# A change to a kernel

A Trainium2 kernel in raw Bass. Each change is traced through the code before it is run; then its result is given, and at the end why.

## The kernel

This version passes the check below. Lines that stand in the diff are not repeated here, as marked.

~~~python
import concourse.bass as bass
# ... lines 2 to 7 stand in the diff
ACT = mybir.ActivationFunctionType
AX = mybir.AxisListType
class Tile:
    def __init__(self, loop, ahead):
        self.loop, self.ahead = loop, ahead
    def __add__(self, n):
        return Tile(self.loop, self.ahead + n)
    def __sub__(self, n):
        return Tile(self.loop, self.ahead - n)
    def times(self, each, more=0):
        if isinstance(self.loop, int):
            return (self.loop + self.ahead) * each + more
        return self.loop * each + (self.ahead * each + more)
    def odd(self):
        return (self.loop + self.ahead) % 2
    def below(self, n):
        return isinstance(self.loop, int) and self.loop + self.ahead < n
def afm_tower(nc, gnn, ids, tables, w1, b1, w2, b2, w3, attn_w, attn_b, out):
    P = 128
    B, D = gnn.shape
    F = len(tables)
    T = B // P
    K = (F - 1) // 2
    FX = F + K
    PAIRS = K * F
    HALF = PAIRS // 2
    GROUPS = 4
# ... lines 35 to 58 stand in the diff
            return ctx.enter_context(nc.sbuf_tensor(name, shape, dt))
        def pb(name, shape):
            return ctx.enter_context(nc.psum_tensor(name, shape, FP32))
        def sem(name):
            return ctx.enter_context(nc.semaphore(name))
        ids_all = sb("ids_all", [P, T, F], I32)
        ids_now = sb("ids_now", [P, F], I32)
        ids_seen = sb("ids_seen", [P, 1], I32)
# ... lines 67 to 92 stand in the diff
        neg_max = sb("neg_max", [P, 1])
# ... lines 94 to 104 stand in the diff
        s_ids_now = sem("ids_now_copied")
        s_gather = sem("rows_gathered")
        s_store = sem("rows_stored")
        s_fields = sem("fields_loaded")
        s_small = sem("small_inputs_loaded")
        s_weights = sem("mlp_weights_loaded")
        s_const = sem("constants_made")
        s_zero = sem("dve_zeros_made")
        s_setup_t = sem("setup_transposed")
# ... lines 114 to 119 stand in the diff
        s_max = sem("max_ready")
        s_exp = sem("exp_ready")
        s_inv = sem("softmax_chain")
        s_attn = sem("attn_rows_ready")
        s_filled = {k: sem(f"{k}_filled") for k in ("attn_t", "fields", "mlp", "x_t")}
        s_emptied = {k: sem(f"{k}_emptied") for k in ("attn_t", "fields", "mlp", "x_t")}
        s_weighted = sem("weighted_ready")
# ... lines 127 to 133 stand in the diff
            with eng.Fori(0, T - 2) as loop:
                body(Tile(loop, 1), True, True)
            body(Tile(0, T - 1), True, False)
        @block.sync
        def _(sp):
            sp.dma_start(ids_all[:], ids.rearrange("(t p) f -> p t f", p=P)).then_inc(s_ids, 16)
            sp.dma_start(attn_w_rows, attn_w).then_inc(s_small, 16)
            sp.dma_start(gnn_rows, gnn.rearrange("(t p) a -> p t a", p=P)).then_inc(s_small, 16)
            sp.dma_start(attn_b_sb[:], attn_b.rearrange("(a n) -> a n", n=1), allow_slow_non_contiguous=True).then_inc(s_small, 16)
            sp.dma_start(w1_sb[:], w1.rearrange("(k p) n -> p k n", p=P)).then_inc(s_weights, 16)
            sp.dma_start(w2_sb[:], w2.rearrange("(k p) n -> p k n", p=P)).then_inc(s_weights, 16)
            sp.dma_start(w3_sb[:], w3.rearrange("(k p) n -> p (k n)", p=P), allow_slow_non_contiguous=True).then_inc(s_weights, 16)
            sp.dma_start(b1_sb[:], b1.rearrange("(m p) -> p m", p=P), allow_slow_non_contiguous=True).then_inc(s_weights, 16)
# ... lines 147 to 182 stand in the diff
                pool.wait_ge(s_ids_now, t.times(2, 1))
                nc.gpsimd.tensor_tensor(ids_seen[:], ids_now[:, 0:1], ids_now[:, 1:2], ALU.add).then_inc(s_ids_now, 1)
                for f in range(F):
                    nc.gpsimd.indirect_dma_start(
                        out=x_rows[:, f, :], out_offset=None, in_=tables[f],
                        in_offset=bass.IndirectOffsetOnAxis(ap=ids_now[:, f:f + 1], axis=0),
                    ).then_inc(s_gather, 16)
            pool.wait_ge(s_ids, 16)
            gather(Tile(0, 0), first=True)
            nc.gpsimd.memset(ident[:], 1.0).then_inc(s_const, 1)
            pool.wait_ge(s_const, 1)
            nc.gpsimd.affine_select(out=ident[:], in_=ident[:], compare_op=ALU.is_equal, fill=0.0, base=0,
                                    pattern=[[-1, P]], channel_multiplier=1).then_inc(s_const, 1)
            pool.wait_ge(s_const, 2)
            with pool.Fori(0, T - 1) as loop:
                gather(Tile(loop, 1))
        @block.scalar
        def _(act):
            def relus(t, s, j):
                act.wait_ge(s_hidden, t.times(P, s * GROUPS + j + 1))
# ... lines 203 to 210 stand in the diff
                nc.scalar.activation(dst, scores_v, ACT.Exp, bias=neg_max[:, 0:1],
# ... lines 212 to 252 stand in the diff
                part, sample, field = lo.ap
                lo = bass.AP(tensor=lo.tensor, offset=lo.offset, ap=[part, sample, [0, K], field])
                hi = x[:, :, 1:1 + F]
# ... lines 256 to 261 stand in the diff
                src = gnn_t[:, bass.ds(t.times(P), P)].rearrange("a (g s) -> a g s", g=GROUPS)
                nc.vector.tensor_scalar(dst, src, 1.0, None, ALU.mult).then_inc(s_blocks, 1)
            def row_max(t):
                dve.wait_ge(s_red, (t + 1).times(STEPS))
                nc.vector.tensor_reduce(neg_max[:, 0:1], scores_v, AX.XY, ALU.max, negate=True)\
                    .then_inc(s_max, 1)
            def attn(t):
                dve.wait_ge(s_exp, t.times(1, 1))
                nc.vector.reciprocal(inv_sum[:, 0:1], exp_sum[:, 0:1]).then_inc(s_inv, 1)
                dve.wait_ge(s_inv, t.times(2, 1))
                nc.vector.tensor_scalar(inv_par[:], parity[:], inv_sum[:, 0:1], None, ALU.mult)\
                    .then_inc(s_inv, 1)
                dve.wait_ge(s_inv, t.times(2, 2))
                for q in ODD:
                    first = attn_rows[:, q * FX + 1:q * FX + 2]
                    dst = bass.AP(tensor=first.tensor, offset=first.offset,
                                  ap=[first.ap[0], [1, K], [2 * FX + 1, F]])
# ... lines 279 to 370 stand in the diff
                    pe.wait_ge(s_exp, t.times(1))
                for h in range(2):
                    nc.tensor.matmul(scores[:, h, 0:HALF], zeros[:, 0:P], zeros[:], start=True, stop=False,
                                     skip_group_check=True)
            def reduce_step(t, s):
                if s == 0:
                    open_scores(t)
                    pe.wait_ge(s_blocks, t.times(1, 1))
                pe.wait_ge(s_fm, t.times(P, (s + 1) * GROUPS))
                for h in range(2):
                    for j in range(GROUPS):
                        at = j * PAIRS + h * HALF
                        last = nc.tensor.matmul(scores[32 * j:32 * j + 32, h, 0:HALF], gnn_blocks[:, j, s, :],
                                                fm[:, s % 2, at:at + HALF], start=False, stop=s == STEPS - 1,
# ... lines 385 to 483 stand in the diff
    from concourse import mybir as _mybir
    from concourse.bass_utils import run_bass_kernel_spmd as _run
    nc = _bacc.Bacc("TRN2", target_bir_lowering=False, num_devices=1)
    arrays = {}
    def given(name):
        a = _np.ascontiguousarray(inputs[name])
        arrays[f"in_{name}"] = a
        return nc.dram_tensor(f"in_{name}", a.shape, _mybir.dt.from_np(a.dtype), kind="ExternalInput").ap()
    fields = inputs["ids"].shape[1]
    args = [given("r_gnn_feature"), given("ids"), [given(f"tbl_{f}") for f in range(fields)]]
    args += [given(n) for n in ("W_top1", "b_top1", "W_top2", "b_top2", "W_top3", "L0_rec_attn_W", "L0_rec_attn_b")]
    out = nc.dram_tensor("out_y", (inputs["ids"].shape[0], 1), FP32, kind="ExternalOutput").ap()
    afm_tower(nc, *args, out)
    r = _run(nc, [arrays], core_ids=[0])
    return r.results[0]["out_y"]
~~~

## The check

Each version is built for the chip and then run in the instruction-level simulator with its race detector on. The run must end, and the outputs must be finite and agree with the reference within bounds. A version can fail by a data race, a semaphore race, a deadlock, NaN or inf, wrong values, a read of memory that it has not written, or a refusal by the build. The simulator fills memory that was never written with NaN and refuses most reads of bytes that still belong to an earlier tile.

## Change 1, to the kernel above

~~~diff
--- before.py
+++ after.py
@@ -2,6 +2,7 @@
 from concourse import mybir
 from contextlib import ExitStack
 FP32 = mybir.dt.float32
+FP32R = mybir.dt.float32r
 BF16 = mybir.dt.bfloat16
 I32 = mybir.dt.int32
 ALU = mybir.AluOpType
@@ -35,24 +36,32 @@
     STEPS = P // GROUPS
     H1, H2 = w1.shape[1], w2.shape[1]
     K1, M1, K2, M2 = w1.shape[0] // P, H1 // P, H2 and H1 // P, H2 // P
+    NATIVE = 1
+    SPLIT = GROUPS - NATIVE
     FB = 4
-    FCH = -(-F // FB)
-    YS = 8
+    FU = 2 * FB
+    FUNITS = -(-F // FU)
+    YB = 8
+    YS = 2 * YB
     YR = P // YS
+    FIELD_BUFS = 3
     ODD = range(2)
     jobs = {s: [] for s in range(STEPS)}
-    for c in range(FCH):
-        jobs[2 + c // 2].append(("attn_t", c))
-        jobs[STEPS - 3 - FCH + c].append(("x_t", c))
-    for r in range(YR):
-        jobs[7 + r // 2].append(("fields", r))
+    for c in range(FUNITS):
+        jobs[2 + c].append(("attn_t", c))
+        jobs[STEPS - 5 - FUNITS + c].append(("x_t", c))
+    for n in range(YR):
+        jobs[2 + FUNITS + n].append(("fields", n))
     for n in range(3):
-        jobs[15 + n + (n > 0)].append(("mlp", n))
-    bank_of, n = {}, 0
+        jobs[3 + FUNITS + YR + 2 * n].append(("mlp", n))
+    COUNT = {"attn_t": FUNITS, "fields": YR, "mlp": 3, "x_t": FUNITS}
+    RING = 3
+    units = []
     for s in range(STEPS):
-        for job in jobs[s]:
-            bank_of[job] = n % 2
-            n += 1
+        if s == STEPS - 1:
+            units += [None] * (-(len(units) + GROUPS) % RING)
+        units += [("sample", s * GROUPS + j) for j in range(GROUPS)] + jobs[s]
+    place = {u: n for n, u in enumerate(units) if u}
     ctx = ExitStack()
     with ctx:
         def sb(name, shape, dt=FP32):
@@ -67,26 +76,30 @@
         x_rows = sb("x_rows", [P, F, D])
         xt = sb("xt", [D, 2, P, FX])
         inner = sb("inner", [D, 2, GROUPS * PAIRS])
+        inner_hi = sb("inner_hi", [D, 2, SPLIT * PAIRS], FP32R)
+        inner_lo = sb("inner_lo", [D, 2, SPLIT * PAIRS], FP32R)
         fm = sb("fm", [P, 2, GROUPS * PAIRS])
         gnn_blocks = sb("gnn_blocks", [P, GROUPS, STEPS, STEPS])
-        x_fields = sb("x_fields", [P, P // 2, D])
+        x_fields = sb("x_fields", [P, FIELD_BUFS, YS // 2, D])
         attn_rows = sb("attn_rows", [P, F * 2 * FX])
         exp_rows = sb("exp_rows", [P, PAIRS])
         attn_t = sb("attn_t", [2 * FX, F, P])
-        weighted = sb("weighted", [D, 2, YS, F])
+        weighted = sb("weighted", [D, YS, F])
         w1_sb = sb("w1_sb", [P, K1, H1])
         w2_sb = sb("w2_sb", [P, K2, H2])
         w3_sb = sb("w3_sb", [P, M2])
         b1_sb = sb("b1_sb", [P, M1])
         b2_sb = sb("b2_sb", [P, M2])
         attn_wt = sb("attn_wt", [D, P])
+        attn_wt_hi = sb("attn_wt_hi", [D, P], FP32R)
+        attn_wt_lo = sb("attn_wt_lo", [D, P], FP32R)
         attn_b_sb = sb("attn_b_sb", [P, 1])
         gnn_t = sb("gnn_t", [P, B])
         pooled = sb("pooled", [D, P])
         pooled100 = sb("pooled100", [D, P])
         h1 = sb("h1", [P, M1, P])
         h2 = sb("h2", [P, M2, P])
-        y_row = sb("y_row", [1, B])
+        y_row = sb("y_row", [1, P])
         ident = sb("ident", [P, P])
         zeros = sb("zeros", [P, HALF], BF16)
         parity = sb("parity", [P, 2])
@@ -94,11 +107,12 @@
         exp_sum = sb("exp_sum", [P, 1])
         inv_sum = sb("inv_sum", [P, 1])
         inv_par = sb("inv_par", [P, 2])
-        gnn_rows = x_fields[:, 0:T, :]
-        attn_w_rows = x_fields[:, T, :]
-        hidden = [pb(f"hidden{i}", [P, 2, 512]) for i in range(2)]
+        gnn_rows = x_fields[:, 0, 0:T, :]
+        attn_w_rows = x_fields[:, 1, 0, :]
+        ring = [pb(f"ring{i}", [P, 2, 512]) for i in range(RING)]
         scores = pb("scores", [P, 2, 512])
-        side = [pb(f"side{i}", [P, 512]) for i in range(2)]
+        def banks(unit):
+            return ring[place[unit] % RING]
         scores_v = scores[:, :, 0:HALF]
         table_rows = nc.dram_tensor("x_dram", (B, F, D), FP32, kind="Internal").ap()
         s_ids = sem("ids_loaded")
@@ -114,6 +128,8 @@
         s_setup = sem("setup_copied")
         s_blocks = sem("gnn_blocks_written")
         s_inner = sem("inner_ready")
+        s_hi = sem("inner_hi_ready")
+        s_lo = sem("inner_lo_ready")
         s_hidden = sem("hidden_ready")
         s_fm = sem("fm_ready")
         s_red = sem("step_reduced")
@@ -127,7 +143,13 @@
         s_pooled = sem("pooled_summed")
         s_pooled100 = sem("pooled_scaled")
         s_out = sem("out_stored")
-        COUNT = {"attn_t": FCH, "fields": YR, "mlp": 3, "x_t": FCH}
+        def taken_out(t, unit):
+            kind, n = unit
+            if kind == "sample":
+                return s_fm, t.times(P, n + 1)
+            if kind == "fields":
+                return s_weighted, t.times(YR, n + 1)
+            return s_emptied[kind], t.times(COUNT[kind], n + 1)
         block = ctx.enter_context(nc.Block())
         def tiles(eng, body):
             body(Tile(0, 0), False, True)
@@ -147,36 +169,44 @@
             sp.dma_start(b2_sb[:], b2.rearrange("(m p) -> p m", p=P), allow_slow_non_contiguous=True).then_inc(s_weights, 16)
             def store_rows(t):
                 sp.wait_ge(s_gather, t.times(16 * F, 16 * F))
-                sp.wait_ge(s_small, 48)
                 sp.dma_start(table_rows[bass.ds(t.times(P), P), :, :], x_rows[:]).then_inc(s_store, 16)
-            def load_fields(t, first=False):
-                sp.wait_ge(s_store, t.times(16, 16))
-                if first:
-                    sp.wait_ge(s_setup, 3)
-                else:
-                    sp.wait_ge(s_filled["mlp"], t.times(3, -2))
-                rows = table_rows[bass.ds(t.times(P), P), :, :].rearrange("(s q) f d -> q f s d", q=2)
+            def load_fields(t, r):
+                rows = table_rows[bass.ds(t.times(P, r * YS), YS), :, :].rearrange("(s q) f d -> q f s d", q=2)
+                to = x_fields[:, (r + YR * 0) % FIELD_BUFS, :, :]
                 for q in ODD:
-                    sp.dma_start(x_fields[q * FX:q * FX + F], rows[q]).then_inc(s_fields, 16)
-                    sp.dma_start(x_fields[q * FX + F:(q + 1) * FX], rows[q, 0:K]).then_inc(s_fields, 16)
+                    sp.dma_start(to[q * FX:q * FX + F], rows[q]).then_inc(s_fields, 16)
+                    sp.dma_start(to[q * FX + F:(q + 1) * FX], rows[q, 0:K]).then_inc(s_fields, 16)
+            def after(t, store):
+                for r in range(YR):
+                    if r == 0:
+                        sp.wait_ge(s_store, t.times(16, 16))
+                    if r < FIELD_BUFS and not t.below(1):
+                        last = [n for n in range(YR) if n % FIELD_BUFS == r][-1]
+                        sp.wait_ge(s_filled["fields"], t.times(YR, last + 1 - YR))
+                    if r >= FIELD_BUFS:
+                        sp.wait_ge(s_filled["fields"], t.times(YR, r - FIELD_BUFS + 1))
+                    load_fields(t, r)
+                if store:
+                    store_rows(t + 2)
+                sp.wait_ge(s_emptied["mlp"], t.times(3, 3))
+                sp.dma_start(out[bass.ds(t.times(P), P), :].rearrange("b n -> n b"), y_row[:]).then_inc(s_out, 16)
             store_rows(Tile(0, 0))
-            load_fields(Tile(0, 0), first=True)
             store_rows(Tile(0, 1))
-            with sp.Fori(0, T - 2) as loop:
-                load_fields(Tile(loop, 1))
-                store_rows(Tile(loop, 2))
-            load_fields(Tile(0, T - 1))
-            sp.wait_ge(s_emptied["mlp"], 3 * T)
-            sp.dma_start(out.rearrange("b n -> n b"), y_row[:]).then_inc(s_out, 16)
+            sp.wait_ge(s_setup, 3)
+            after(Tile(0, 0), True)
+            with sp.Fori(0, T - 3) as loop:
+                after(Tile(loop, 1), True)
+            after(Tile(0, T - 2), False)
+            after(Tile(0, T - 1), False)
             sp.wait_ge(s_store, 16 * T)
-            sp.wait_ge(s_out, 16)
+            sp.wait_ge(s_out, 16 * T)
         @block.gpsimd
         def _(pool):
             def gather(t, first=False):
                 if not first:
                     pool.wait_ge(s_ids_now, t.times(2))
                     pool.wait_ge(s_gather, t.times(16 * F))
-                    pool.wait_ge(s_filled["x_t"], t.times(FCH))
+                    pool.wait_ge(s_filled["x_t"], t.times(FUNITS))
                     pool.wait_ge(s_store, t.times(16))
                 nc.gpsimd.tensor_copy(ids_now[:], ids_all[:, bass.ds(t.times(1), 1), :].rearrange("p t f -> p (t f)"))\
                     .then_inc(s_ids_now, 1)
@@ -203,8 +233,13 @@
                 if j == 0 and not (s < 2 and t.below(1)):
                     act.wait_ge(s_red, t.times(STEPS, s - 1))
                 dst = fm[:, s % 2, j * PAIRS:(j + 1) * PAIRS].rearrange("p (h n) -> p h n", h=2)
-                nc.scalar.activation(dst, hidden[j % 2][:, :, 0:HALF], ACT.Relu,
+                nc.scalar.activation(dst, banks(("sample", s * GROUPS + j))[:, :, 0:HALF], ACT.Relu,
                                      bias=attn_b_sb[:, 0:1]).then_inc(s_fm, 1)
+            def round_inner(t, s):
+                act.wait_ge(s_inner, t.times(STEPS, s + 1))
+                if not (t.below(1) and s < 2):
+                    act.wait_ge(s_hidden, t.times(P, (s - 1) * GROUPS))
+                nc.scalar.copy(inner_hi[:, s % 2, :], inner[:, s % 2, NATIVE * PAIRS:]).then_inc(s_hi, 1)
             def exps(t):
                 act.wait_ge(s_max, t.times(1, 1))
                 dst = exp_rows[:].rearrange("p (h n) -> p h n", h=2)
@@ -212,41 +247,65 @@
                                      accum_out=exp_sum[:, 0:1]).then_inc(s_exp, 1)
             def evacuate(t, job):
                 kind, c = job
+                src = banks(job)
+                act.wait_ge(s_filled[kind], t.times(COUNT[kind], c + 1))
+                if kind in ("attn_t", "x_t"):
+                    n = min(FU, F - FU * c)
+                    h = -(-n // FB)
+                    src = src[:, 0:h, 0:min(n, FB) * P].rearrange("p h (f b) -> p (h f) b", b=P)
                 if kind == "attn_t":
-                    n = min(FB, F - FB * c)
-                    act.wait_ge(s_filled[kind], t.times(FCH, c + 1))
-                    nc.scalar.copy(attn_t[:, FB * c:FB * c + n, :],
-                                   side[bank_of[job]][0:2 * FX, 0:n * P].rearrange("p (f b) -> p f b", b=P))\
-                        .then_inc(s_emptied[kind], 1)
+                    last = nc.scalar.copy(attn_t[:, FU * c:FU * c + n, :], src[0:2 * FX])
+                if kind == "x_t":
+                    for at in (0, F)[:1 + (FU * c < K)]:
+                        dst = xt[:, bass.ds(t.odd(), 1), :, at + FU * c:at + FU * c + n]\
+                            .rearrange("d o b f -> d f (o b)")
+                        last = nc.scalar.copy(dst, src)
                 if kind == "mlp" and c < 2:
                     m, b, h = ((M1, b1_sb, h1), (M2, b2_sb, h2))[c]
-                    act.wait_ge(s_filled[kind], t.times(3, c + 1))
                     for i in range(m):
-                        last = nc.scalar.activation(h[:, i, :], side[bank_of[job]][:, i * P:(i + 1) * P],
+                        last = nc.scalar.activation(h[:, i, :], src[:, 0, i * P:(i + 1) * P],
                                                     ACT.Relu, bias=b[:, i:i + 1])
-                    last.then_inc(s_emptied[kind], 1)
+                if kind == "mlp" and c == 2:
+                    if not t.below(1):
+                        act.wait_ge(s_out, t.times(16))
+                    last = nc.scalar.copy(y_row[:], src[0:1, 0, 0:P])
+                last.then_inc(s_emptied[kind], 1)
             def tile(t, before, behind):
                 for s in range(STEPS):
                     relus(t, s, 0)
                     if before and s == 1:
                         exps(t - 1)
-                    if before and s > 0:
-                        for job in jobs[s - 1]:
-                            evacuate(t - 1, job)
                     for j in range(1, GROUPS):
                         relus(t, s, j)
+                    if s < STEPS - 2:
+                        round_inner(t, s + 2)
+                    elif behind:
+                        round_inner(t + 1, s + 2 - STEPS)
+                    for job in jobs[s]:
+                        if job[0] == "x_t" and behind:
+                            evacuate(t + 1, job)
+                        if job[0] in ("attn_t", "mlp") and before:
+                            evacuate(t - 1, job)
             act.wait_ge(s_small, 48)
             act.wait_ge(s_weights, 80)
+            act.wait_ge(s_setup, 3)
+            nc.scalar.copy(attn_wt_hi[:], attn_wt[:]).then_inc(s_setup, 1)
+            for c in range(FUNITS):
+                evacuate(Tile(0, 0), ("x_t", c))
+            for s in range(2):
+                round_inner(Tile(0, 0), s)
             tiles(act, tile)
             exps(Tile(0, T - 1))
             for s in range(STEPS):
                 for job in jobs[s]:
-                    evacuate(Tile(0, T - 1), job)
+                    if job[0] in ("attn_t", "mlp"):
+                        evacuate(Tile(0, T - 1), job)
         @block.vector
         def _(dve):
             def product(t, s):
                 if not (t.below(1) and s < 2):
-                    dve.wait_ge(s_hidden, t.times(P, (s - 1) * GROUPS))
+                    dve.wait_ge(s_hidden, t.times(P, (s - 2) * GROUPS + NATIVE))
+                    dve.wait_ge(s_lo, t.times(STEPS, s - 1))
                 x = xt[:, bass.ds(t.odd(), 1), s:(GROUPS - 1) * STEPS + s + 1:STEPS, :]\
                     .rearrange("d o g f -> d (o g) f")
                 lo = x[:, :, 0:F]
@@ -256,6 +315,10 @@
                 hi = bass.AP(tensor=hi.tensor, offset=hi.offset, ap=[part, sample, [1, K], field])
                 dst = inner[:, s % 2, :].rearrange("d (g k f) -> d g k f", g=GROUPS, k=K)
                 nc.vector.tensor_tensor(dst, lo, hi, ALU.mult).then_inc(s_inner, 1)
+            def rest_of_inner(t, s):
+                dve.wait_ge(s_hi, t.times(STEPS, s + 1))
+                nc.vector.tensor_tensor(inner_lo[:, s % 2, :], inner[:, s % 2, NATIVE * PAIRS:],
+                                        inner_hi[:, s % 2, :].bitcast(FP32), ALU.subtract).then_inc(s_lo, 1)
             def gnn_block(t):
                 b = gnn_blocks[:].rearrange("a g s c -> a g (s c)")
                 dst = b[:, :, 0:(STEPS - 1) * (STEPS + 1) + 1:STEPS + 1]
@@ -279,92 +342,99 @@
                     last = nc.vector.tensor_scalar(dst, exp_rows[:].rearrange("p (k i) -> p k i", k=K),
                                                    inv_par[:, q:q + 1], None, ALU.mult)
                 last.then_inc(s_attn, 1)
-            def evacuate_x(t, c):
-                n = min(FB, F - FB * c)
-                dve.wait_ge(s_filled["x_t"], t.times(FCH, c + 1))
-                src = side[bank_of[("x_t", c)]][:, 0:n * P].rearrange("d (f b) -> d f b", b=P)
-                for at in (0, F)[:1 + (FB * c < K)]:
-                    dst = xt[:, bass.ds(t.odd(), 1), :, at + FB * c:at + FB * c + n]\
-                        .rearrange("d o b f -> d f (o b)")
-                    last = nc.vector.tensor_scalar(dst, src, 1.0, None, ALU.mult)
-                last.then_inc(s_emptied["x_t"], 1)
             def weigh(t, r):
-                w = weighted[:, r % 2, :, :]
                 dve.wait_ge(s_filled["fields"], t.times(YR, r + 1))
-                x = xt[:, bass.ds(t.odd(), 1), YS * r:YS * r + YS, 0:F].rearrange("d o b f -> d (o b) f")
-                y = side[bank_of[("fields", r)]][:, 0:YS * F].rearrange("d (b f) -> d b f", f=F)
+                x = xt[:, bass.ds(t.odd(), 1), YS * r:YS * r + YS, 0:F].rearrange("d o (h b) f -> d (o h) b f", h=2)
+                y = banks(("fields", r))[:, :, 0:YB * F].rearrange("d h (b f) -> d h b f", f=F)
+                w = weighted[:].rearrange("d (h b) f -> d h b f", h=2)
                 nc.vector.tensor_tensor(w, y, x, ALU.mult).then_inc(s_weighted, 1)
-                if r > 0:
-                    dve.wait_ge(s_pooled, t.times(YR, r))
                 dve.wait_ge(s_weighted, t.times(YR, r + 1))
-                nc.vector.tensor_reduce(pooled[:, YS * r:YS * r + YS], w, AX.X, ALU.add)\
+                nc.vector.tensor_reduce(pooled[:, YS * r:YS * r + YS], weighted[:], AX.X, ALU.add)\
                     .then_inc(s_pooled, 1)
+                dve.wait_ge(s_pooled, t.times(YR, r + 1))
                 if r == YR - 1:
-                    dve.wait_ge(s_pooled, t.times(YR, YR))
                     nc.vector.tensor_scalar(pooled100[:], pooled[:], 100.0, None, ALU.mult)\
                         .then_inc(s_pooled100, 1)
-            def evacuate(t, job):
-                kind, c = job
-                if kind == "fields":
-                    weigh(t, c)
-                if kind == "mlp" and c == 2:
-                    dve.wait_ge(s_filled[kind], t.times(3, 3))
-                    nc.vector.tensor_scalar(y_row[0:1, bass.ds(t.times(P), P)], side[bank_of[job]][0:1, 0:P],
-                                            1.0, None, ALU.mult).then_inc(s_emptied[kind], 1)
             def tile(t, before, behind):
                 for s in range(STEPS):
-                    if before and s == 0:
-                        row_max(t - 1)
-                        gnn_block(t)
+                    if s < STEPS - 1:
+                        rest_of_inner(t, s + 1)
+                    elif behind:
+                        rest_of_inner(t + 1, 0)
                     if s < STEPS - 2:
                         product(t, s + 2)
                     elif behind:
                         if s == STEPS - 2:
-                            dve.wait_ge(s_emptied["x_t"], (t + 2).times(FCH))
+                            dve.wait_ge(s_emptied["x_t"], (t + 2).times(FUNITS))
                         product(t + 1, s + 2 - STEPS)
+                    if before and s == 0:
+                        row_max(t - 1)
+                        gnn_block(t)
                     if before and s == 1:
                         attn(t - 1)
                     for job in jobs[s]:
-                        if job[0] == "x_t" and behind:
-                            evacuate_x(t + 1, job[1])
-                        if job[0] != "x_t" and before:
-                            evacuate(t - 1, job)
+                        if job[0] == "fields" and before:
+                            weigh(t - 1, job[1])
             nc.vector.memset(gnn_blocks[:], 0.0).then_inc(s_zero, 1)
             nc.vector.memset(attn_rows[:], 0.0).then_inc(s_zero, 1)
             nc.vector.memset(zeros[:], 0.0).then_inc(s_zero, 1)
             dve.wait_ge(s_const, 2)
             nc.vector.tensor_reduce(parity[:], ident[:].rearrange("p (n q) -> p q n", q=2), AX.X, ALU.add)\
                 .then_inc(s_zero, 1)
-            for n in range(2):
-                dve.wait_ge(s_setup_t, n + 1)
-                nc.vector.tensor_copy(gnn_t[:, n * 4 * P:(n + 1) * 4 * P], side[n][:]).then_inc(s_setup, 1)
-            dve.wait_ge(s_setup_t, 3)
-            nc.vector.tensor_copy(attn_wt[:], side[0][:, 0:P]).then_inc(s_setup, 1)
+            dve.wait_ge(s_setup_t, 1)
+            nc.vector.tensor_copy(gnn_t[:].rearrange("a (h b) -> a h b", h=2), ring[0][:]).then_inc(s_setup, 1)
+            dve.wait_ge(s_setup_t, 2)
+            nc.vector.tensor_copy(attn_wt[:], ring[1][:, 0, 0:P]).then_inc(s_setup, 2)
+            dve.wait_ge(s_setup, 4)
+            nc.vector.tensor_tensor(attn_wt_lo[:], attn_wt[:], attn_wt_hi[:].bitcast(FP32), ALU.subtract)\
+                .then_inc(s_setup, 1)
             dve.wait_ge(s_zero, 4)
-            dve.wait_ge(s_setup, 2)
             gnn_block(Tile(0, 0))
-            for c in range(FCH):
-                evacuate_x(Tile(0, 0), c)
-            dve.wait_ge(s_emptied["x_t"], FCH)
+            dve.wait_ge(s_emptied["x_t"], FUNITS)
             product(Tile(0, 0), 0)
             product(Tile(0, 0), 1)
+            rest_of_inner(Tile(0, 0), 0)
             tiles(dve, tile)
             row_max(Tile(0, T - 1))
             attn(Tile(0, T - 1))
             for s in range(STEPS):
                 for job in jobs[s]:
-                    evacuate(Tile(0, T - 1), job)
+                    if job[0] == "fields":
+                        weigh(Tile(0, T - 1), job[1])
         @block.tensor
         def _(pe):
-            def hidden_of(t, s):
+            def claim(t, unit, before, behind):
+                n = place[unit] - RING
+                while n >= 0:
+                    old = units[n]
+                    there = old and (old[0] == "sample" or (behind if old[0] == "x_t" else before))
+                    if there:
+                        of = t if old[0] == "sample" else t + 1 if old[0] == "x_t" else t - 1
+                        pe.wait_ge(*taken_out(of, old))
+                        return
+                    n -= RING
+                if not t.below(1):
+                    assert units[n][0] == "sample"
+                    pe.wait_ge(*taken_out(t - 1, units[n]))
+            def hidden_of(t, s, before, behind):
                 pe.wait_ge(s_inner, t.times(STEPS, s + 1))
                 for j in range(GROUPS):
-                    if not (t.below(1) and s == 0 and j < 2):
-                        pe.wait_ge(s_fm, t.times(P, s * GROUPS + j - 1))
+                    unit = ("sample", s * GROUPS + j)
+                    claim(t, unit, before, behind)
+                    if j == NATIVE:
+                        pe.wait_ge(s_lo, t.times(STEPS, s + 1))
                     for h in range(2):
-                        at = j * PAIRS + h * HALF
-                        last = nc.tensor.matmul(hidden[j % 2][:, h, 0:HALF], attn_wt[:],
-                                                inner[:, s % 2, at:at + HALF], start=True, stop=True)
+                        dst = banks(unit)[:, h, 0:HALF]
+                        if j < NATIVE:
+                            at = j * PAIRS + h * HALF
+                            last = nc.tensor.matmul(dst, attn_wt[:], inner[:, s % 2, at:at + HALF],
+                                                    start=True, stop=True)
+                            continue
+                        at = (j - NATIVE) * PAIRS + h * HALF
+                        hi, lo = inner_hi[:, s % 2, at:at + HALF], inner_lo[:, s % 2, at:at + HALF]
+                        nc.tensor.matmul(dst, attn_wt_lo[:], hi, start=True, stop=False)
+                        nc.tensor.matmul(dst, attn_wt_hi[:], lo, start=False, stop=False)
+                        last = nc.tensor.matmul(dst, attn_wt_hi[:], hi, start=False, stop=True)
                     last.then_inc(s_hidden, 1)
             def open_scores(t):
                 if not t.below(1):
@@ -385,99 +455,85 @@
                                                 skip_group_check=True)
                 last.then_inc(s_red, 1)
             def transpose_x(t, c):
-                bank = side[bank_of[("x_t", c)]]
                 if c == 0:
                     pe.wait_ge(s_gather, t.times(16 * F, 16 * F))
-                    if not t.below(2):
-                        pe.wait_ge(s_emptied["mlp"], (t - 1).times(3))
-                if c >= 2:
-                    pe.wait_ge(s_emptied["x_t"], t.times(FCH, c - 1))
-                for n in range(min(FB, F - FB * c)):
-                    last = nc.tensor.transpose(bank[:, n * P:(n + 1) * P], x_rows[:, FB * c + n, :], ident[:])
+                for n in range(min(FU, F - FU * c)):
+                    last = nc.tensor.transpose(banks(("x_t", c))[:, n // FB, n % FB * P:(n % FB + 1) * P],
+                                               x_rows[:, FU * c + n, :], ident[:])
                 last.then_inc(s_filled["x_t"], 1)
-            def work(t, job, last_tile=False):
+            def work(t, job):
                 kind, c = job
-                bank = side[bank_of[job]]
+                bank = banks(job)
                 if kind == "attn_t":
                     if c == 0:
                         pe.wait_ge(s_attn, t.times(1, 1))
-                        if last_tile:
-                            pe.wait_ge(s_emptied["mlp"], t.times(3))
-                        else:
-                            pe.wait_ge(s_emptied["x_t"], (t + 2).times(FCH))
-                    if c >= 2:
-                        pe.wait_ge(s_emptied[kind], t.times(FCH, c - 1))
                     cols = attn_rows[:].rearrange("p (i c) -> p i c", i=F)
-                    for n in range(min(FB, F - FB * c)):
-                        last = nc.tensor.transpose(bank[0:2 * FX, n * P:(n + 1) * P], cols[:, FB * c + n, :],
-                                                   ident[:])
-                    last.then_inc(s_filled[kind], 1)
+                    for n in range(min(FU, F - FU * c)):
+                        last = nc.tensor.transpose(bank[0:2 * FX, n // FB, n % FB * P:(n % FB + 1) * P],
+                                                   cols[:, FU * c + n, :], ident[:])
                 if kind == "fields":
-                    if c < 2:
-                        pe.wait_ge(s_emptied["attn_t"], (t + 1).times(FCH))
-                    else:
-                        pe.wait_ge(s_weighted, t.times(YR, c - 1))
                     if c == 0:
-                        pe.wait_ge(s_fields, (t + 1).times(64))
+                        pe.wait_ge(s_emptied["attn_t"], t.times(FUNITS, FUNITS))
+                    pe.wait_ge(s_fields, t.times(YR * 64, (c + 1) * 64))
                     for n in range(YS // 2):
                         pair = c * (YS // 2) + n
                         rhs = attn_t[:, :, 2 * pair:2 * pair + 2].rearrange("p i b -> p b i")
-                        last = nc.tensor.matmul(bank[:, n * 2 * F:(n + 1) * 2 * F], x_fields[0:2 * FX, pair, :],
-                                                rhs, start=True, stop=True)
-                    last.then_inc(s_filled[kind], 1)
-                if kind == "mlp" and c == 0:
-                    pe.wait_ge(s_weighted, (t + 1).times(YR))
-                    pe.wait_ge(s_pooled100, t.times(1, 1))
+                        h, at = divmod(n, YB // 2)
+                        last = nc.tensor.matmul(bank[:, h, at * 2 * F:(at + 1) * 2 * F],
+                                                x_fields[0:2 * FX, c % FIELD_BUFS, n, :], rhs, start=True, stop=True)
+                if kind == "mlp":
                     g = gnn_t[:, bass.ds(t.times(P), P)]
-                    for m in range(M1):
-                        for k, z in enumerate((g, pooled100[:], g)):
-                            last = nc.tensor.matmul(bank[:, m * P:(m + 1) * P], w1_sb[:, k, m * P:(m + 1) * P], z,
-                                                    start=k == 0, stop=k == K1 - 1)
-                    last.then_inc(s_filled[kind], 1)
-                if kind == "mlp" and c == 1:
-                    pe.wait_ge(s_emptied[kind], t.times(3, 1))
-                    for m in range(M2):
-                        for k in range(K2):
-                            last = nc.tensor.matmul(bank[:, m * P:(m + 1) * P], w2_sb[:, k, m * P:(m + 1) * P],
-                                                    h1[:, k, :], start=k == 0, stop=k == K2 - 1)
-                    last.then_inc(s_filled[kind], 1)
-                if kind == "mlp" and c == 2:
-                    pe.wait_ge(s_emptied[kind], t.times(3, 2))
-                    for k in range(M2):
-                        last = nc.tensor.matmul(bank[0:1, 0:P], w3_sb[:, k:k + 1], h2[:, k, :],
-                                                start=k == 0, stop=k == M2 - 1)
-                    last.then_inc(s_filled[kind], 1)
+                    w, ins, m_of = ((w1_sb, (g, pooled100[:], g), M1),
+                                    (w2_sb, [h1[:, k, :] for k in range(K2)], M2),
+                                    (w3_sb, [h2[:, k, :] for k in range(M2)], 1))[c]
+                    if c == 0:
+                        pe.wait_ge(s_pooled100, t.times(1, 1))
+                    else:
+                        pe.wait_ge(s_emptied[kind], t.times(3, c))
+                    for m in range(m_of):
+                        for k, z in enumerate(ins):
+                            cols = w[:, k, m * P:(m + 1) * P] if c < 2 else w[:, k:k + 1]
+                            dst = bank[:, 0, m * P:(m + 1) * P] if c < 2 else bank[0:1, 0, 0:P]
+                            last = nc.tensor.matmul(dst, cols, z, start=k == 0, stop=k == len(ins) - 1)
+                last.then_inc(s_filled[kind], 1)
             def tile(t, before, behind):
                 for s in range(STEPS):
-                    hidden_of(t, s)
+                    hidden_of(t, s, before, behind)
                     if s > 0:
                         reduce_step(t, s - 1)
                     elif before:
                         reduce_step(t - 1, STEPS - 1)
                     for job in jobs[s]:
                         if job[0] == "x_t" and behind:
+                            claim(t, job, before, behind)
                             transpose_x(t + 1, job[1])
                         if job[0] != "x_t" and before:
+                            claim(t, job, before, behind)
                             work(t - 1, job)
             pe.wait_ge(s_const, 2)
             pe.wait_ge(s_small, 48)
-            for n in range(2):
-                for i in range(4):
-                    last = nc.tensor.transpose(side[n][:, i * P:(i + 1) * P], gnn_rows[:, n * 4 + i, :], ident[:])
-                last.then_inc(s_setup_t, 1)
-            pe.wait_ge(s_setup, 1)
-            nc.tensor.transpose(side[0][:, 0:P], attn_w_rows, ident[:]).then_inc(s_setup_t, 1)
-            pe.wait_ge(s_setup, 3)
+            for i in range(T):
+                last = nc.tensor.transpose(ring[0][:, i // 4, i % 4 * P:(i % 4 + 1) * P], gnn_rows[:, i, :], ident[:])
+            last.then_inc(s_setup_t, 1)
+            nc.tensor.transpose(ring[1][:, 0, 0:P], attn_w_rows, ident[:]).then_inc(s_setup_t, 1)
+            pe.wait_ge(s_setup, 5)
             pe.wait_ge(s_weights, 80)
-            for c in range(FCH):
+            for c in range(FUNITS):
+                if c >= RING:
+                    pe.wait_ge(s_emptied["x_t"], c - RING + 1)
                 transpose_x(Tile(0, 0), c)
+            pe.wait_ge(s_emptied["x_t"], FUNITS)
             pe.wait_ge(s_zero, 4)
             tiles(pe, tile)
             reduce_step(Tile(0, T - 1), STEPS - 1)
-            for s in range(STEPS):
-                for job in jobs[s]:
-                    if job[0] != "x_t":
-                        work(Tile(0, T - 1), job, last_tile=True)
+            tail = [job for s in range(STEPS) for job in jobs[s] if job[0] != "x_t"]
+            for n, job in enumerate(tail):
+                same = [old for old in tail[:n] if place[old] % RING == place[job] % RING]
+                if same:
+                    pe.wait_ge(*taken_out(Tile(0, T - 1), same[-1]))
+                else:
+                    pe.wait_ge(s_fm, T * P)
+                work(Tile(0, T - 1), job)
 def kernel(**inputs):
     import numpy as _np
     import concourse.bacc as _bacc
~~~

### Trace

1. The hunks in diff order.
 - Constants: FP32R; NATIVE=1, SPLIT=3; FU=8, FUNITS, YS=16, YR=8, FIELD_BUFS=3; new `jobs` steps; `units`/`place` over a ring of 3.
 - SBUF: `inner_hi`/`inner_lo`, `attn_wt_hi`/`attn_wt_lo`; `x_fields` becomes three buffers; `weighted` becomes single; `y_row` shrinks.
 - PSUM: `hidden`+`side` become `ring`, 3 pairs of banks, plus `scores`.
 - Semaphores: `s_hi`, `s_lo`, `taken_out`.
 - SP: per-r field loads and a per-tile store of y.
 - Pool: wait constant FUNITS.
 - ACT: `round_inner`, evacuation of x_t, attn_t and mlp.
 - DVE: `rest_of_inner`, two-bank `weigh`, new setup copies.
 - PE: `claim`, fp32r triples, two-bank jobs, tail.

2. Shapes. The gnn setup of 2·4 transposes gives T=8, and STEPS=32. F is not printed. Old attn_t jobs at 2+c//2 ending before step 7 fit FCH=9, so F=33 is used as a working value: K=16, FX=49, PAIRS=528, HALF=264, FUNITS=5.
 PSUM: 3·2+2 = 8 banks, exactly full.
 SBUF, with H1=512 and H2=256 assumed, in bytes:
 - xt 50176, x_rows 16896, inner+fm 33792, hi+lo 25344, gnn_blocks 16384.
 - attn_rows 12936, exp_rows 2112, attn_t 16896, weighted 2112, x_fields 12288.
 - The rest is about 22800.
 The sum is about 211700, under about 212800. Growth over the passing code is 25344+1024−20480−3584 = 2304. The widths are unseen, so a small risk stays open.

3. Ring arithmetic. Jobs: attn_t at steps 2..6, fields 7..14, mlp 16/18/20, x_t 22..26. Before the last step's four samples, padding is (−149)%3 = 1, so the list has 150 units, a multiple of 3. Does the bank order join across tiles? Place 0 walks to n=−3, `units[-3]` = sample 125, place 147, bank 0. The assert holds, and `pe.wait_ge(*taken_out(t - 1, units[n]))` orders it. In tile 0 non-x_t jobs are skipped and the walk continues to an executed unit. Each earlier occupant was itself claimed, so one wait suffices. Bank reuse is ordered.

4. Setup. DVE gives `s_setup` 1, then +2 = 3; ACT waits 3 and makes it 4; DVE waits 4 and makes 5; PE waits 5. No other increment can meet these values. The compute increment of 2 is unusual: the Trainium skill's overview lists compute semaphores as incremented by 1, and nothing printed shows a refusal. Prologue x_t: places differ by 5, so c and c−3 share a bank; `pe.wait_ge(s_emptied["x_t"], c - RING + 1)` names unit c−3. Correct. `x_fields` buffers 0 and 1 hold gnn and attn_W rows until SP's `sp.wait_ge(s_setup, 3)`, after their transposes were copied.

5. hi/lo pipeline. product(s) overwrites slot s%2. The PE read of j=0 at step s−2 is covered by s_hidden (s−2)·4+1. The ACT and DVE reads of s−2 are covered by s_lo s−1. round_inner(s) waits s_inner s+1 and s_hidden (s−1)·4, so PE has finished step s−2; the DVE read of the old hi precedes product(s) through s_lo. rest_of_inner(s) follows s_hi. PE waits s_lo s+1 before j=1. At a tile start, s=0 gives tP−4: step 30 of the tile before, correct. The operand dtypes pair fp32r with fp32r, and the subtractions read bitcast FP32. The error is the dropped lo·lo plus rounding of lo, so values stay close.

6. Can this cycle? Step s: ACT round_inner(s+2) needs product(s+2), which needs rest(s) and one hidden unit of step s. DVE rest(s+1) needs s_hi s+2, made by ACT at step s−1. row_max now follows product(2), so PE's last reduce and ACT's relus run on. No cycle.

7. x_t evacuation on ACT. Slot (t+1)%2 was read by weigh(t−1) at steps 7..14. PE at step 16 waits `s_pooled100`, then transposes at step 22, and ACT waits `s_filled["x_t"]`. Ordered. With F=33, n is 8 or 1, so the `(h f)` shapes match; f<16 is copied twice, c=0 and 1.

8. weigh. Field matmuls use 4·66=264 columns in each of two banks; the DVE view is [D,2,8,33]. `weighted` is reused only after `dve.wait_ge(s_pooled, t.times(YR, r + 1))`. There is one PSUM input. `pooled100` is safe through PE order of mlp and later fields.

9. y_row and gather. ACT waits `s_out` 16t before overwriting; one out DMA is in flight at a time. x_rows: gather(t) waits filled 5t and store 16t. Stores 0 and 1 are separated by that gather. SP covers t=0, 1..5, 6, 7 with stores 2..7. Closed.

10. Field loads: buffer reuse. r=3 waits filled 8t+1, so buffer 0 has been read; r=0 of the next tile waits 8t−1, the seventh fill of the previous tile (n=6). r=1 waits 8t and r=2 waits 8t−2. WAR is ordered.

11. Field loads: arrival. SP issues four DMAs for r=0, then r=1, then r=2, with no wait between them when t=0: `if r >= FIELD_BUFS` does not apply. All twelve add 16 to the one `s_fields`. PE waits `pe.wait_ge(s_fields, t.times(YR * 64, (c + 1) * 64))`, that is 64 for c=0 while up to 192 may be in flight. Must the first 64 come from r=0? The Trainium skill's DMA page says completion is not FIFO per issuing engine, that each engine's increments arrive separately, and that two DMAs in flight on one semaphore can satisfy a wait before the first has landed. So r=1's increments can fill for a missing piece of r=0, and PE would read `x_fields[0:2*FX, 0, n, :]` too early.

12. Does another line close step 11? `s_store` orders only the source. `s_emptied["attn_t"]` concerns the rhs. The filled waits begin at r=3 in tile 0 and do not separate r=0, r=1 and r=2; r=3 is issued when r=1 and r=2 may still be open. Middle trip t=3: 1536+64 with r=0..2 in flight again. Last c=7 waits 512(t+1), which is a full count. The old code waited for all 64 of a tile's only loads before the next were issued. `s_small`, `s_weights` and `s_gather` are likewise waited at full counts. Nothing printed closes it.

13. Tail. Jobs on a bank with an earlier tail job wait for its taken_out; the others wait s_fm T·P. The DVE and ACT lists mirror the order. It ends.

14. Weighing. The ring, the hi/lo handshake and the xt reuse close. The field-load semaphore stays open on every tile, first at c=0 of tile 0: a wait that increments of different DMAs can meet, with the early read of `x_fields` as its result. The forecast is a semaphore race. The doubt is whether the detector takes the SP queue's DMAs as completing in order, in which case the version would pass. The SBUF margin and the increment of 2 are lesser risks.

Verdict before the run: it fails with a semaphore race (chance of passing: 40 in 100).

### Result

The version failed with a semaphore race.

~~~text
SemaphoreRace: PE (I-5201) waits for semaphore $104 fields_loaded >= 64, which can be met by SP (I-67) (incremented it to 16), SP (I-68) (incremented it to 32), SP (I-69) (incremented it to 48), SP (I-70) (incremented it to 64) and also by SP (I-75) (incremented it to 144), SP (I-76) (incremented it to 160), SP (I-77) (incremented it to 176), SP (I-78) (incremented it to 192): on hardware the wait may pass after either.
~~~

## Trying a fix

Step 11 found this. I-67 to I-70 are the counted 64 of the r=0 load; I-75 to I-78, reaching 144 to 192, match r=2, also in flight. The repair needs one semaphore per `x_fields` buffer, so that buffer reuse orders its loads.

~~~diff
--- before.py
+++ after.py
@@ -120,5 +120,5 @@
         s_gather = sem("rows_gathered")
         s_store = sem("rows_stored")
-        s_fields = sem("fields_loaded")
+        s_fields = [sem(f"fields_loaded{i}") for i in range(FIELD_BUFS)]
         s_small = sem("small_inputs_loaded")
         s_weights = sem("mlp_weights_loaded")
@@ -175,6 +175,6 @@
                 to = x_fields[:, (r + YR * 0) % FIELD_BUFS, :, :]
                 for q in ODD:
-                    sp.dma_start(to[q * FX:q * FX + F], rows[q]).then_inc(s_fields, 16)
-                    sp.dma_start(to[q * FX + F:(q + 1) * FX], rows[q, 0:K]).then_inc(s_fields, 16)
+                    sp.dma_start(to[q * FX:q * FX + F], rows[q]).then_inc(s_fields[r % FIELD_BUFS], 16)
+                    sp.dma_start(to[q * FX + F:(q + 1) * FX], rows[q, 0:K]).then_inc(s_fields[r % FIELD_BUFS], 16)
             def after(t, store):
                 for r in range(YR):
@@ -475,5 +475,6 @@
                     if c == 0:
                         pe.wait_ge(s_emptied["attn_t"], t.times(FUNITS, FUNITS))
-                    pe.wait_ge(s_fields, t.times(YR * 64, (c + 1) * 64))
+                    loads = len(range(c % FIELD_BUFS, YR, FIELD_BUFS))
+                    pe.wait_ge(s_fields[c % FIELD_BUFS], t.times(loads * 64, (c // FIELD_BUFS + 1) * 64))
                     for n in range(YS // 2):
                         pair = c * (YS // 2) + n
~~~

The buffers take 3, 3 and 2 loads a tile, so their waits advance by 192, 192 and 128. Each later load on a buffer follows `s_filled["fields"]`, hence the PE wait for the load before it, across tiles as well. Two more semaphores are needed and no more SBUF. The full-count waits on `s_store`, `s_gather` and `s_out` stay ordered. A second race or a value outside the bounds, hidden so far, is the remaining risk. Chance of passing: 84 in 100.

The patched version passed the check.

The run confirms that separate semaphores close the race and that no further fault stops the check; the patched version was not run on a chip. The patch cures the fault and gives up no prefetch, only two more semaphores. One reason in the forecast is loose: in "The full-count waits on `s_store`", SP's first wait asks for 16 when store 1 may already be issued. It is safe because gather 1 waits for store 0.

## Why change 1 failed

The DMA page of the Trainium skill decides the case: DMAs of one issuing engine need not complete in issue order, and those in flight on one semaphore can fill each other's count.

The first kernel issued one group of four per tile. The next group waited on `s_filled["mlp"]`, behind PE's full-count wait.

On a chip, PE could read stale `x_fields`; the page reports stale reads of this kind on trn2.

The trace in hindsight. Step 11 decided it, and step 12 closed the escapes. The full count at c=7 holds because SP's mlp wait precedes the next tile's loads. Step 2 rests on guessed widths and F=33; ten old chunks would also fit steps 2 to 6, so F is not proved. Step 14's doubt is settled: the detector does not take SP's DMAs as completing in order. The message is a race found after the build, so the build refused neither the SBUF size nor `.then_inc(s_setup, 2)`, and the patched version passed with both.

To carry over. Where several DMAs raise one semaphore, as when one load per tile is split over prefetched buffers, check every wait for a partial count. Each increment that the wait does not count must be ordered after the wait, or after the increments that it counts. A wait that only guards buffer reuse does not show by itself which load has landed.
